# A change to a kernel

A Trainium2 kernel in raw Bass. Each change is traced through the code before it is run; then its result is given, and at the end why.

## The inputs

The reference program's inputs, by name, type and shape:

~~~text
L0_attn_x: float32 [2, 2048, 256]
L0_attn_qkv_w: float32 [256, 768]
L0_attn_qkv_b: float32 [768]
L0_attn_out_w: float32 [256, 256]
L0_attn_out_b: float32 [256]
L0_ffn_g1: float32 [256]
L0_ffn_be1: float32 [256]
L0_ffn_mix_w: float32 [256, 256]
L0_ffn_mix_b: float32 [256]
L0_ffn_g2: float32 [256]
L0_ffn_be2: float32 [256]
L0_ffn_router_w: float32 [256, 8]
L0_ffn_w1: float32 [8, 256, 1024]
L0_ffn_b1: float32 [8, 1024]
L0_ffn_w2: float32 [8, 1024, 256]
L0_ffn_b2: float32 [8, 256]
~~~

## The kernel

This version passes the check below. Parts that the changes do not touch are left out, as marked.

~~~python
import concourse.bass as bass
from concourse import mybir
from contextlib import ExitStack
F32 = mybir.dt.float32
BF16 = mybir.dt.bfloat16
I32 = mybir.dt.int32
U32 = mybir.dt.uint32
ALU = mybir.AluOpType
ACT = mybir.ActivationFunctionType
AX = mybir.AxisListType
B, S, D = 2, 2048, 256
H, HD = 16, 16
E, F = 8, 1024
P = 128
# ... lines 15 to 42 left out
    def sb(self, name, shape, dtype):
        return self.stack.enter_context(self.nc.sbuf_tensor(name, shape, dtype))
    def ps(self, name, shape, dtype=F32):
        return self.stack.enter_context(self.nc.psum_tensor(name, shape, dtype))
    def sem(self, name):
        return self.stack.enter_context(self.nc.semaphore(name))
class Chain:
    def __init__(self, engine, sem, base=0):
        self.engine, self.sem, self.base, self.n = engine, sem, base, 0
# ... lines 52 to 504 left out
def maxima(nc, dram, keep):
    with ExitStack() as stack:
# ... lines 507 to 525 left out
        with nc.Block() as block:
            @block.sync
            def _(sp):
                wide = sp.value_load(keep["wide"][0:1, 0:1], min_val=0, max_val=P)
                with sp.If(wide > 0):
                    sp.wait_ge(keep["stored_mid"][1], 16 * QC)
                    sp.sem_inc(stored, 16)
                    sp.sem_inc(parts_turned, 1)
# ... lines 534 to 620 left out
def norm_scratch(m, name, tiles=GT):
    w = {"stats": m.sb(name + "_stats", [P, tiles, 6], F32),
         "bits": m.sb(name + "_bits", [P, tiles], I32)}
    for n in ("var", "apart", "mean2", "rstd", "shift", "half", "t"):
        w[n] = m.sb(f"{name}_{n}", [P, tiles], F32)
    return {n: t[tuple(slice(None) for _ in t.shape)] for n, t in w.items()}
def load_k(sp, dram, keep, b, q, pieces=range(len(K_ORDER))):
    for n in pieces:
        src = dram["qk"][1][K_ORDER[n], (b * H + q * QUAD) * HD:(b * H + (q + 1) * QUAD) * HD, :]
        sp.dma_start(keep["k_rows"][n * HD:(n + 1) * HD, quad(q), :],
                     src.rearrange("(h w) n -> w h n", w=HD)).then_inc(keep["loaded_k"][q], 16)
def load_q_rows(sp, dram, keep, b, c, q):
    u, cols = q % 2, bass.ds(c * 512, 512)
    for n, part in enumerate(Q_ORDER):
        src = dram["qk"][0][part, (b * H + q * QUAD) * HD:(b * H + (q + 1) * QUAD) * HD, cols]
        sp.dma_start(keep["q_rows"][u][n * HD:(n + 1) * HD, :, :],
                     src.rearrange("(h w) n -> w h n", w=HD)).then_inc(keep["loaded_q"][u], 16)
    sp.dma_start(keep["q_rows"][u][ROWS:ROWS_M, :, :],
                 dram["negmax"][b * H + q * QUAD:b * H + (q + 1) * QUAD, :, cols]
                 .rearrange("h t n -> t h n")).then_inc(keep["loaded_q"][u], 16)
def attend_route_experts(nc, dram, keep):
    PAIR = 2
    BUFFERS = 3
    NG = KT * QUAD // PAIR
    RING = 6
    NB = UNITS * NG
    NR = UNITS * KT
    LEAD = 2 * KT
    JOBS = 10
    OUT_AT = {14: (0, 0), 16: (0, 1), 18: (0, 2), 20: (0, 3), 24: (1, 0), 28: (1, 1), 32: (1, 2), 33: (1, 3)}
    NORM_AT = {54: 0, 56: 1}
    MIX_AT = {60: (0, 0), 62: (0, 1), 64: (0, 2), 65: (0, 3), 68: (1, 0), 72: (1, 1), 76: (1, 2), 80: (1, 3)}
    SENT_AT = {92: 0, 94: 1}
    ROUTER_AT = {97: 0, 98: 4}
    COUNT_AT = 118
    LATE_V_FROM, LATE_V_EVERY = 8, 7
    W1_DMAS = P // 32
    PIECE_DMAS = P // 32 + 1
    with ExitStack() as stack:
        m = Mem(nc, stack)
        k_rows = keep["k_rows"]
        probs_at = BH * KT * HD
        q_at = probs_at + RING * PAIR * 512
        probs = keep["w2_place"][:, probs_at:q_at].rearrange("p (r n) -> p r n", r=RING)
        q_rows = keep["q_rows"]
        v_one = [m.sb(f"at_v{u}", [P, QUAD, KT, 2 * HD], F32) for u in range(2)]
        o_sb = [m.sb(f"at_o{u}", [P, 512], F32) for u in range(2)]
        den = m.sb("at_den", [P, 512], F32)
        heads_T = m.sb("at_heads_T", [P, KC, 512], F32)
        p_s = [m.ps(f"at_s{i}", [P, PAIR * 512]) for i in range(BUFFERS)]
        p_o = m.ps("at_po", [P, 512])
        small = m.ps("at_small", [P, 512])
        out_w = m.sb("rt_out_w", [P, KC, D], F32)
        mix_w = m.sb("rt_mix_w", [P, KC, D], F32)
        router_w = m.sb("rt_router_w", [P, KC, E], F32)
        rows = {n: m.sb("rt_" + n, [P, D], F32) for n in ("out_b", "g1", "be1", "mix_b", "g2", "be2")}
        x_in = m.sb("rt_x_in", [P, GT, D], F32)
        late_xT, w_v = keep["late_xT"], keep["w_v"]
        x1, norm1, x2 = [keep["late"][:, u, :].rearrange("p (a n) -> p a n", a=GT) for u in range(LATE + 1)]
        total = m.sb("rt_total", [P, GT, D], F32)
        sent_rows = m.sb("rt_sent_rows", [P, 2, GT, ROW], F32)
        turned = m.sb("rt_turned", [P, KC, 512], F32)
        w = norm_scratch(m, "rt_ln")
        logit = m.sb("rt_logit", [P, GT, E], F32)
        lmax = m.sb("rt_lmax", [P, GT], F32)
        prob = m.sb("rt_prob", [P, GT, E], F32)
        prob_sum = m.sb("rt_prob_sum", [P, GT], F32)
        top = m.sb("rt_top", [P, GT, 8], F32)
        top_i = m.sb("rt_top_i", [P, GT, 8], U32)
        top_f = m.sb("rt_top_f", [P, 2, GT], F32)
        chosen = m.sb("rt_chosen", [P, 2, GT, E], F32)
        both = m.sb("rt_both", [P, GT, E], BF16)
        place = m.sb("rt_place", [P, GT, E], F32)
        picked = m.sb("rt_picked", [P, 2, GT, E], F32)
        pos_f = m.sb("rt_pos_f", [P, 2, GT], F32)
        pos = m.sb("rt_pos", [P, 2, GT], U32)
        home = m.sb("rt_home", [P, 2, GT], I32)
        iota_e = m.sb("rt_iota_e", [P, E], F32)
        lower = m.sb("rt_lower", [P, P], BF16)
        ones = m.sb("rt_ones", [P, P], BF16)
        zero_rows = m.sb("rt_zero_rows", [P, D], F32)
        pad_home = m.sb("rt_pad_home", [P, E, 2], I32)
        spare = m.sb("rt_spare", [P, 1], F32)
        spare_y = m.sb("ex_spare_y", [P, 1], F32)
        spare_a = m.sb("at_spare_a", [P, 1], F32)
        spare_v = m.sb("rt_spare_v", [P, 1], F32)
        carry = m.sb("rt_carry", [P, E], F32)
        scratch = {"iota_e": iota_e, "iota_t": m.sb("rt_iota_t", [P, EARLY], F32),
                   "tiles_i": m.sb("rt_tiles_i", [P, E], I32), "row": m.sb("rt_row", [P, EARLY], F32),
                   "passed": m.sb("rt_passed", [P, EARLY, E], F32)}
        scratch.update({n: m.sb("rt_" + n, [P, E], F32) for n in ("count", "tiles", "cum", "cum2", "used")})
        FC = F // P
        W1_RING = 3
        XR = SLOT_TILES
        room = keep["place"]
        at_quad, at_v, at_probs = 2 * S, 2 * S * UNITS, 2 * S * UNITS + probs_at
        w1_at = [at_v + BH * KT * HD // 2, at_v + BH * KT * HD // 2 + KC * F, 0]
        w1_now = [room[:, a:a + KC * F].rearrange("p (s n) -> p s n", s=KC) for a in w1_at]
        hT = room[:, KC * F:2 * KC * F].rearrange("p (u s n) -> p u s n", u=2, s=FC)
        w2 = room[:, at_quad:at_quad + E * FC * D].rearrange("p (e s n) -> p e s n", e=E, s=FC)
        b2 = room[:, at_probs:at_probs + E * D].rearrange("p (e n) -> p e n", e=E)
        xT = m.sb("ex_xT", [P, 2, KC, P], F32)
        y_at = at_probs + E * D
        y = room[:, y_at:y_at + 2 * D].rearrange("p (u n) -> p u n", u=2)
        biased = room[:, y_at + 2 * D:y_at + 3 * D]
        rows_now = v_one[0][:, :, :, :].rearrange("p h a w -> p (h a w)")[:, 0:XR * ROW].rearrange("p (r n) -> p r n", r=XR)
        AFTER = GROUPS * NB
        p_h = [p_s[(AFTER - 2 + u) % BUFFERS][:, 0:FC * P].rearrange("p (s n) -> p s n", s=FC) for u in range(2)]
        p_y = [p_s[AFTER % BUFFERS][:, u * 512:u * 512 + D] for u in range(2)]
        p_x = p_o[:, 0:KC * P].rearrange("p (s n) -> p s n", s=KC)
        p_x_first = small[:, :].rearrange("p (t s n) -> p t s n", t=2, s=KC)
        loaded_q = keep["loaded_q"]
        loaded_k = keep["loaded_k"]
        v_ones = m.sem("at_v_ones")
        v_copied = m.sem("at_v_copied")
        scored = m.sem("at_scored")
        exp_done = m.sem("at_exp_done")
        weighed = m.sem("at_weighed")
        o_copied = m.sem("at_o_copied")
        den_ready = m.sem("at_den_ready")
        o_normed = m.sem("at_o_normed")
        repacked = [m.sem(f"at_repacked{u}") for u in range(2)]
        small_done = m.sem("at_small_done")
        small_read = m.sem("at_small_read")
        loaded_w = m.sem("rt_loaded_w")
        loaded_x = m.sem("rt_loaded_x")
        constants_ready = m.sem("rt_constants_ready")
        carry_ready = m.sem("rt_carry_ready")
        step = m.sem("rt_step")
        x_biased = m.sem("rt_x_biased")
        norm1_ready = m.sem("rt_norm1_ready")
        total_ready = m.sem("rt_total_ready")
        x2_ready = m.sem("rt_x2_ready")
        kept = m.sem("rt_kept")
        kept_stored = m.sem("rt_kept_stored")
        norm2_ready = m.sem("rt_norm2_ready")
        doubled = m.sem("rt_doubled")
        shifted = m.sem("rt_shifted")
        router_exp = m.sem("rt_router_exp")
        both_ready = m.sem("rt_both_ready")
        placed = m.sem("rt_placed")
        scattered = m.sem("rt_scattered")
        sent = m.sem("rt_sent")
        padded = m.sem("rt_padded")
        made = m.sem("rt_made")
        ended = m.sem("rt_ended")
        PIECES = NT // GT
        HALF = PIECES // 2
        DVE_FROM = {HALF: 0, HALF + 1: GT, HALF + 2: 0, HALF + 3: 2}
        DVE_ORDER = [g for g in range(HALF, PIECES) if DVE_FROM[g] < GT]
        ACT_ORDER = [g for g in range(HALF, PIECES) if DVE_FROM[g]]
        final = room[:, at_quad:at_quad + NT * D].rearrange("p (a n) -> p a n", a=NT)
        w_final = norm_scratch(m, "cb_ln", NT)
        loaded_sum = [m.sem(f"cb_loaded{g}") for g in range(PIECES)]
        w_halves = [{n: t[:, h * NT // 2:(h + 1) * NT // 2] for n, t in w_final.items()} for h in range(2)]
        step_final = m.sem("cb_step")
        normed_act = m.sem("cb_normed_act")
        normed_dve = m.sem("cb_normed_dve")
        stored = m.sem("cb_stored")
        sums = dram["rows_out"][0:T, :].rearrange("(p a) n -> p a n", p=P)
        out_rows = dram["out"].rearrange("b s c -> (b s) c").rearrange("(p a) n -> p a n", p=P)
        def piece(g):
            return slice(g * GT, (g + 1) * GT)
        planned = m.sem("ex_planned")
        loaded_w2 = m.sem("ex_loaded_w2")
        loaded_w1 = [m.sem(f"ex_loaded_w1_{u}") for u in range(W1_RING)]
        loaded_rows = [m.sem(f"ex_loaded_rows{r}") for r in range(XR)]
        loaded_b2 = m.sem("ex_loaded_b2")
        x_turned = m.sem("ex_x_turned")
        xT_ready = m.sem("ex_xT_ready")
        xT_made = m.sem("ex_xT_made")
        hidden = m.sem("ex_hidden")
        h_ready = m.sem("ex_h_ready")
        y_done = m.sem("ex_y_done")
        y_scaled = m.sem("ex_y_scaled")
        y_ready = m.sem("ex_y_ready")
        added = m.sem("ex_added")
        x_rows = dram["x"].rearrange("b s c -> (b s) c")
        v_all = keep["v_all"]
        identity = keep["identity"]
        STEPS = 3 * LN_STEPS + 19
        LAST = GROUPS - 1
        EARLY_TURNS, TURNS = EARLY // XR, -(-TILES // XR)
        TAIL_TURNS = 3
        FIRST_PIECED = TAIL_TURNS * XR
        TAIL_AT = {3: (14, 16, 18, 20), 4: (24, 28, 32, 33), 9: (54,), 10: (56,), 11: (60, 62, 64, 65),
                   12: (68, 72, 76, 80), 17: (92,), 18: (94,), 19: (97, 98), 26: (118,)}
        SEND_ROUNDS = {0: (3, 5, 8, 10, 13, 15), 1: (18, 21)}
        ROUTER_AFTER, SEND_AFTER = 10, 15
        def slot(i, n):
            return (i * NB + n) % RING
        def scores(i, n):
            return p_s[(i * NB + n) % BUFFERS]
        def rounds_reading(n):
            before = 0 if n >= 0 else NR
            n = n % NB
            return (n // NG) * KT + n % NG // PAIR + 1 - before
        def rounds_at(g):
            if g < 4:
                return {2: (0,), 3: (1,)}.get(g, ())
            return (g // PAIR,) if g % PAIR else ()
        def spread(name):
            return rows[name][:, :].unsqueeze(1).broadcast_to([P, GT, D])
        def as_stored(rows, f):
            return rows[f % KC * P:f % KC * P + P, :].rearrange("(s h n) c -> h n s c", s=KC, n=32)[f // KC, :, :, :]
        def sent_part(n, s):
            return sent_rows[:, n, :, 0:D].rearrange("p a (f s n) -> p s a f n", s=KC, n=32)[:, s, :, :, :]
        def natural(rows, s):
            return rows.rearrange("p a (s f n) -> p s a f n", s=KC, n=32)[:, s, :, :, :]
        def first_job(i):
            return LATE_JOBS + (i - 1) * JOBS
        def late_v(n):
            k, off = divmod(n - LATE_V_FROM, LATE_V_EVERY)
            if off or not 0 <= k < LATE * GT * KC:
                return None
            return k // (GT * KC), k // (2 * KC) % 2, k % (2 * KC)
        with nc.Block() as block:
            @block.sync
            def _(sp):
                def load_q(b, c, q, unit):
                    sp.wait_ge(scored, unit * NG + NG)
                    load_q_rows(sp, dram, keep, b, c, q)
                def repack(unit):
                    if isinstance(unit, int) and unit < 0:
                        return
                    i, q = unit // UNITS, unit % UNITS
                    sp.wait_ge(o_normed, unit + 1)
                    if i:
                        sp.wait_ge(small_done, first_job(i) + 2)
                    for h in range(QUAD):
                        row = (q % 2) * QUAD * HD + h * HD
                        sp.dma_start(heads_T[row:row + HD, q // 2, :], o_sb[q % 2][2 * HD * h:2 * HD * h + HD, :]
                                     ).then_inc(repacked[q % 2], 16)
                def load_x(i):
                    sp.wait_ge(x_biased, i + 1)
                    sp.dma_start(x_in[:, :, :], x_rows[bass.ds(i * 512, 512), :].rearrange("(a p) n -> p a n", p=P)
                                 ).then_inc(loaded_x, 16)
                def keep_sum(i):
                    sp.wait_ge(kept, i + 2)
                    sp.dma_start(dram["rows_out"][bass.ds(i * 512, 512), :].rearrange("(a p) n -> p a n", p=P),
                                 total[:, :, :]).then_inc(kept_stored, 16)
                sp.sem_inc(scored, 2 * NG)
                def load_first_k(q):
                    load_k(sp, dram, keep, 0, q)
                    sp.dma_start(k_rows[ROWS:ROWS_M, quad(q), :], k_rows[ROWS:ROWS_M, quad(0), :]
                                 ).then_inc(loaded_k[q], 16)
                load_first_k(1)
                load_q(0, 0, 1, 1)
                sp.wait_ge(scored, 2 * NG + NG // 2)
                load_first_k(2)
                load_q(0, 0, 2, 2)
                repack(0)
                load_first_k(3)
                load_q(0, 0, 3, 3)
                for dst, src in ((out_w, "out_w"), (mix_w, "mix_w")):
                    sp.dma_start(dst[:, :, :], dram[src].rearrange("(s p) n -> p s n", p=P)).then_inc(loaded_w, 16)
                for f in range(P // 32):
                    sp.dma_start(router_w[32 * f:32 * f + 32, :, :], as_stored(dram["router_w"], f)
                                 ).then_inc(loaded_w, 16)
                repack(1)
# ... lines 881 to 913 left out
                def load_rows(i, r):
                    row = sp.value_load(keep["tile_row"][0:1, bass.ds(i, 1)], min_val=0, max_val=E * REGION - P)
                    if not (isinstance(i, int) and i < XR):
                        sp.wait_ge(added, i * 16 - XR * 16 + 16)
                    sp.dma_start(rows_now[:, r, :], dram["rows_in"][bass.ds(row, P), :]).then_inc(loaded_rows[r], 16)
                def load_w1_as_stored(i, u):
                    e = sp.value_load(keep["tile_expert"][0:1, bass.ds(i, 1)], min_val=0, max_val=E - 1)
                    src = dram["w1"][bass.ds(e, 1), :, :].rearrange("o f n -> (o f) n")
                    if not (isinstance(i, int) and i < W1_RING):
# ... lines 923 to 925 left out
                def load_pieces(i, r):
                    row = sp.value_load(keep["tile_row"][0:1, bass.ds(i, 1)], min_val=0, max_val=E * REGION - P)
                    sp.wait_ge(added, i * 16 - XR * 16 + 16)
# ... lines 929 to 934 left out
                def load_w1(i, u):
                    e = sp.value_load(keep["tile_expert"][0:1, bass.ds(i, 1)], min_val=0, max_val=E - 1)
                    src = dram["w1"][bass.ds(e, 1), :, :].rearrange("o (s p) n -> p (o s) n", p=P)
                    if not (isinstance(i, int) and i < W1_RING):
# ... lines 939 to 988 left out
                def pad(e):
                    end = sp.value_load(keep["ends"][0:1, e:e + 1], min_val=0, max_val=E * REGION - P)
                    sp.dma_start(dram["rows_in"][bass.ds(end, P), 0:D], zero_rows[:, :]).then_inc(padded, 16)
# ... lines 992 to 1006 left out
                sp.wait_ge(added, TILES * 16)
# ... lines 1008 to 1023 left out
            def _(pool):
# ... lines 1025 to 1036 left out
                        pool.wait_ge(norm1_ready, i + 1)
                        nc.gpsimd.tensor_tensor(total[:, :, :], x1[:, :, :], norm1[:, :, :], ALU.add
                                                ).then_inc(total_ready, 1)
                        pool.wait_ge(total_ready, i * 2 + 1)
                        nc.gpsimd.tensor_tensor(total[:, :, :], total[:, :, :], spread("mix_b"), ALU.add
                                                ).then_inc(total_ready, 1)
                        pool.wait_ge(x2_ready, i + 1)
                        nc.gpsimd.tensor_tensor(total[:, :, :], x1[:, :, :], x2[:, :, :], ALU.add
                                                ).then_inc(kept, 1)
                        pool.wait_ge(norm2_ready, i + 1)
                        for s in range(KC):
                            last = nc.gpsimd.tensor_tensor(sent_part(1, s), natural(norm1, s), natural(spread("be2"), s),
                                                           ALU.add)
                        last.then_inc(doubled, 1)
                def send(i, at):
                    if at == 0:
                        pool.wait_ge(placed, i + 1)
                        nc.gpsimd.tensor_tensor(spare[:, :], lmax[:, 0:1], lmax[:, 1:2], ALU.add)
                    n, a = at // GT, at % GT
                    nc.gpsimd.indirect_dma_start(
                        out=dram["rows_in"], in_=sent_rows[:, n, a, :], in_offset=None,
                        out_offset=bass.IndirectOffsetOnAxis(ap=pos[:, n, a:a + 1], axis=0)
                    ).then_inc(scattered, 16)
                def send_beside(i, rounds, first):
                    for k, at_round in enumerate(rounds):
                        pool.wait_ge(weighed, (i + 2) * NR + at_round + LEAD)
                        send(i, first + k)
                def end_sending(i):
                    pool.wait_ge(scattered, (i + 1) * (16 * 2 * GT))
                    pool.sem_inc(sent, 1)
                g = nc.gpsimd
                g.memset(ones[:, :], 1.0).then_inc(constants_ready, 1)
                pool.wait_ge(constants_ready, 1)
                g.affine_select(out=lower[:, :], in_=ones[:, :], compare_op=ALU.is_gt, fill=0.0, base=0,
                                pattern=[[1, P]], channel_multiplier=-1).then_inc(constants_ready, 1)
                g.iota(iota_e[:, :], pattern=[[1, E]], base=0, channel_multiplier=0,
                       allow_small_or_imprecise_dtypes=True).then_inc(constants_ready, 1)
                g.iota(scratch["iota_t"][:, :], pattern=[[1, EARLY]], base=0, channel_multiplier=0,
                       allow_small_or_imprecise_dtypes=True).then_inc(constants_ready, 1)
                g.iota(home[:, :, :], pattern=[[0, 2], [P, GT]], base=0, channel_multiplier=1
                       ).then_inc(constants_ready, 1)
                g.iota(pad_home[:, :, :], pattern=[[P, E], [0, 2]], base=2 * T, channel_multiplier=1
                       ).then_inc(constants_ready, 1)
                g.memset(zero_rows[:, :], 0.0).then_inc(constants_ready, 1)
                pool.wait_ge(constants_ready, 7)
                g.memset(pad_home[:, :, 1:2], 0).then_inc(constants_ready, 1)
                pool.wait_ge(v_ones, 2)
                copy_v(0, (0, 0))
                for q in range(1, UNITS):
                    copy_v(q, (0, q))
                pool.wait_ge(small_read, 1 + LATE_JOBS)
                copy_v(UNITS, (1 // QC, 0))
                pool.wait_ge(loaded_w, 16 * 12)
                pool.sem_inc(kept, 1)
                pool.sem_inc(sent, 1)
                pool.sem_inc(x_biased, 1)
                pool.sem_inc(kept_stored, 16)
                add_bias(0)
                for i in range(1, GROUPS):
                    for q in range(UNITS):
                        if i < LAST or q + 1 < UNITS:
                            copy_v(i * UNITS + q + 1, ((i + (q + 1) // UNITS) // QC, (q + 1) % UNITS))
                        if q == UNITS - 1:
                            add_bias(i)
                        if i >= 2 and q in SEND_ROUNDS:
                            send_beside(i - 2, SEND_ROUNDS[q], 0 if q == 0 else len(SEND_ROUNDS[0]))
                        if i >= 2 and q == 1:
                            end_sending(i - 2)
                        route(i - 1, q)
                def finish(i, r):
                    u = r % 2
                    e = pool.value_load(keep["tile_expert"][0:1, bass.ds(i, 1)], min_val=0, max_val=E - 1)
                    if isinstance(i, int) and i < FIRST_PIECED:
                        pool.wait_ge(x_turned, i + 1)
                    else:
                        pool.wait_ge(xT_made, i - (FIRST_PIECED - 1))
                    nc.gpsimd.tensor_tensor(biased[:, :], b2[:, bass.ds(e, 1), :].rearrange("p o n -> p (o n)"),
                                            rows_now[:, r, D + 1:D + 2].broadcast_to([P, D]), ALU.mult
                                            ).then_inc(y_ready, 1)
                    pool.wait_ge(y_scaled, i + 3)
# ... lines 1117 to 1124 stand in the diff
                        out_offset=bass.IndirectOffsetOnAxis(ap=rows_now[:, r, D:D + 1].bitcast(U32), axis=0),
                        compute_op=ALU.add
                    ).then_inc(added, 16)
                pool.wait_ge(loaded_b2, 16)
                for turn in range(TAIL_TURNS + 1):
                    for r in range(XR):
                        i = turn * XR + r
                        finish(i, r)
                        for group, first in ((LAST - 1, 0), (LAST, SEND_AFTER)):
                            if first <= i < first + GT:
                                send(group, 2 * (i - first))
                                send(group, 2 * (i - first) + 1)
                            if i == first + GT:
                                end_sending(group)
                with pool.Fori(TAIL_TURNS + 1, EARLY_TURNS) as turn:
                    for r in range(XR):
                        finish(turn * XR + r, r)
                pool.wait_ge(planned, 2)
                pool.wait_ge(kept_stored, 16 * (GROUPS + 1))
                with pool.Fori(EARLY_TURNS, TURNS - 1) as turn:
                    for r in range(XR):
                        finish(turn * XR + r, r)
                for i in range((TURNS - 1) * XR, TILES):
                    finish(i, i % XR)
                pool.wait_ge(added, TILES * 16)
            @block.scalar
            def _(act):
                def exponentials(i, routed):
                    for n in range(NB):
                        act.wait_ge(scored, i * NB + n + 1 + 2 * NG)
                        act.wait_ge(weighed, i * NR + rounds_reading(n - RING) + LEAD)
                        nc.scalar.activation(probs[:, slot(i, n), :], scores(i, n)[:, :], ACT.Exp
                                             ).then_inc(exp_done, 1)
                        if routed and n == 104:
                            router(i - 1)
                def router(i):
                    act.wait_ge(shifted, i + 1)
                    nc.scalar.activation(prob[:, :, :], logit[:, :, :], ACT.Exp).then_inc(router_exp, 1)
                def silu(i, r):
                    u = r % 2
                    e = act.value_load(keep["tile_expert"][0:1, bass.ds(i, 1)], min_val=0, max_val=E - 1)
                    act.wait_ge(y_done, i + 1)
                    for fc in range(FC):
                        if fc % (FC // 2) == 0:
                            act.wait_ge(hidden, i * 2 + 1 + fc // (FC // 2))
                        last = nc.scalar.activation(hT[:, u, fc, :], p_h[u][:, fc, :], ACT.Silu,
                                                    bias=keep["b1"][:, bass.ds(e, 1), fc])
                        if fc % (FC // 2) == FC // 2 - 1:
                            last.then_inc(h_ready, 1)
                def copy_xT(i, r):
                    act.wait_ge(x_turned, i + 1)
                    nc.scalar.activation(xT[:, r % 2, :, :], p_x[:, :, :], ACT.Identity).then_inc(xT_ready, 1)
                def scale_y(i, r):
                    u = r % 2
                    act.wait_ge(y_done, i + 3)
                    if not (isinstance(i, int) and i < 2):
                        act.wait_ge(added, i * 16 - 16)
                    nc.scalar.activation(y[:, u, :], p_y[u][:, :], ACT.Identity, scale=rows_now[:, r, D + 1:D + 2]
                                         ).then_inc(y_scaled, 1)
                def tile(turn, r, left):
                    i = turn * XR + r
                    if left > 1:
                        silu(i + 1, (r + 1) % XR)
                    if isinstance(i, int) and i + 3 < FIRST_PIECED:
                        copy_xT(i + 3, (r + 3) % XR)
                    scale_y(i, r)
                nc.scalar.activation(spare_a[:, :], identity[:, 0:1], ACT.Exp)
                exponentials(0, False)
                for i in range(1, GROUPS):
                    exponentials(i, True)
                act.sem_inc(y_scaled, 2)
                act.wait_ge(planned, 1)
                silu(0, 0)
                copy_xT(2, 2)
                for turn in range(TAIL_TURNS):
                    for r in range(XR):
                        tile(turn, r, TILES)
                        if turn * XR + r == ROUTER_AFTER:
                            router(LAST)
                with act.Fori(TAIL_TURNS, EARLY_TURNS - 1) as turn:
                    for r in range(XR):
# ... lines 1206 to 1225 left out
            def _(pe):
# ... lines 1227 to 1337 left out
                def hide(turn, r, i):
                    u, slot = r % 2, r % W1_RING
                    if isinstance(i, int) and i < FIRST_PIECED:
# ... lines 1341 to 1364 left out
                def tile(turn, r, left, between=None):
# ... lines 1366 to 1368 left out
                    if isinstance(i, int) and i == 0:
# ... lines 1370 to 1373 left out
                    if isinstance(i, int) and i + 3 < FIRST_PIECED:
# ... lines 1375 to 1378 left out
                pe.sem_inc(weighed, LEAD)
                pe.sem_inc(o_copied, 1)
                pe.sem_inc(small_read, 1)
                pe.sem_inc(h_ready, 4)
# ... lines 1383 to 1395 left out
                pe.sem_inc(y_done, 2)
# ... lines 1397 to 1410 left out
            def _(dve):
# ... lines 1412 to 1434 left out
                def route(i, steps, job, beside):
# ... lines 1436 to 1472 left out
                    dve.sem_inc(x2_ready, 1)
# ... lines 1474 to 1493 left out
                    dve.sem_inc(shifted, 1)
                    dve.sem_inc(small_read, 1)
# ... lines 1496 to 1527 left out
                    dve.sem_inc(small_read, 1)
# ... lines 1529 to 1539 left out
                dve.sem_inc(doubled, 1)
# ... lines 1541 to 1721 left out
~~~

## The check

Each version is built for the chip and then run in the instruction-level simulator with its race detector on. The run must end, and the outputs must be finite and agree with the reference within bounds. A version can fail by a data race, a semaphore race, a deadlock, NaN or inf, wrong values, a read of memory that it has not written, or a refusal by the build. The simulator fills memory that was never written with NaN and refuses most reads of bytes that still belong to an earlier tile.

## Change 1, to the kernel above

~~~diff
--- before.py
+++ after.py
@@ -1117,8 +1117,8 @@
                     pool.wait_ge(y_ready, i * 2 + 1)
                     nc.gpsimd.tensor_tensor(y[:, u, :], y[:, u, :], biased[:, :], ALU.add).then_inc(y_ready, 1)
                     pool.wait_ge(y_ready, i * 2 + 2)
-                    if not (isinstance(i, int) and i == 0):
-                        pool.wait_ge(added, i * 16)
+                    if not (isinstance(i, int) and i < 2):
+                        pool.wait_ge(added, i * 16 - 16)
                     nc.gpsimd.tensor_tensor(spare_y[:, :], zero_rows[:, 0:1], zero_rows[:, 1:2], ALU.add)
                     nc.gpsimd.indirect_dma_start(
                         out=dram["rows_out"], in_=y[:, u, :], in_offset=None,
~~~

### Trace

1. There is one hunk, in Pool's `finish(i, r)`. The wait ahead of the accumulating scatter changes from `added >= i*16`, skipped for i = 0, to `added >= i*16 - 16`, skipped for i = 0 and 1. It touches semaphore `added`, the source `y[:, u, :]` (u = r % 2), the index column of `rows_now[:, r, ...]`, and DRAM `rows_out`. Shapes, operands and space are unchanged, so nothing new arises for the build.

2. Old counts. Each scatter does `.then_inc(added, 16)`. For i = 1 the wait was 16, for i = 2 it was 32, and for the last tile (TILES-1)*16. Scatter i was issued only after all i earlier scatters had landed, so at most one was in flight and each multiple of 16 named exactly one scatter.

3. New counts. i = 0 has no wait and i = 1 has no wait. i = 2 waits for 16, i = 3 for 32, i = 20 for 304 (19 scatters), and the last for (TILES-2)*16. Scatters i-1 and i may be in flight together.

4. Does another Pool wait hold scatter 1 until scatter 0 lands? `finish(1, 1)` waits `x_turned >= 2`, `y_scaled >= 4`, `y_ready >= 3` and `y_ready >= 4`. `y_scaled` comes from ACT's `scale_y(1, 1)`, whose `added` wait is skipped by `if not (isinstance(i, int) and i < 2)`. The `tensor_tensor` into `spare_y` reads only `zero_rows`, so it waits for no DMA. The sends between tiles increment `scattered`, and `send` waits at most on `placed`. `end_sending` waits on `scattered`, not on `added`. Scatter 0 may therefore still be in flight when scatter 1 goes out.

5. Tile 2 on ACT: `scale_y(2, 2)` waits `y_done >= 5` and `added >= 16`, then rewrites `y[:, 0, :]`, the source of scatter 0. Must the 16 come from scatter 0? Scatters 0 and 1 are both outstanding, each adding 16 to one semaphore. The Trainium skill's DMA page says two DMAs through one engine or queue are not ordered in completion, and that two in flight on one semaphore can fill each other's count. The 16 can thus be scatter 1's, or a mix. The wait has lost its single meaning.

6. Pool's own wait for i = 2, `added >= 16`, has the same two candidates, but it follows `y_scaled >= 5`, which follows ACT's wait. A middle trip, i = 20: `scale_y` waits `added >= 304`, needing scatters 0 to 18, while 18 and 19 may both be in flight. If 19 counts first, `y[:, 0, :]` is overwritten under scatter 18's read. The pattern repeats through the Fori loops.

7. SP's row reuse: `load_rows` waits `added >= i*16 - XR*16 + 16`, that is i-XR+1 scatters. Scatter i-XR reads its index and scale from the same slot `rows_now[:, r, ...]`. If scatter i-XR+1 is in flight as well, its increment can meet this count too. The wait is ambiguous in the same way.

8. DRAM side. The scatter has `compute_op=ALU.add`, which reads a destination and writes it later; a second accumulate landing between loses an addition. Do scatters 0 and 1 name the same rows? Tokens have two experts, so tiles of different experts can share a token, while tiles of one expert hold distinct tokens. The planning that orders tiles is left out. With 2*4096 choices over 8 experts, about 8 tiles of 128 belong to each expert, so adjacent tiles would mostly share an expert if they are laid out by expert. Overlap is then met at an expert boundary, possibly later, and depends on the data. If the detector counts the whole of `rows_out` for each scatter, the race would already stand at tile 1.

9. On that last point, `send` issues several indirect DMAs into `rows_in` on `scattered` with no wait between them, and the base version passes. That suggests indirect writes are not taken as whole-tensor conflicts, though plain scatters may be judged unlike accumulates. Its waiting point, `end_sending`, uses the full count `(i + 1) * (16 * 2 * GT)`, so that pattern gives no cover for the partial count here.

10. Deadlock: thresholds only fall, and the final `added >= TILES*16` is still reached. No hang arises. Accesses stay initialised and in bounds.

11. Weighing: the ambiguity on `added` exists from tile 2 whatever the routing, and is met at `scale_y(2, 2)` and then at Pool's wait. The `rows_out` overlap is real but depends on which tokens neighbouring tiles hold. The forecast is a semaphore race, with a data race on `rows_out` or `y` as the next candidate.

Verdict before the run: it fails with a semaphore race (chance of passing: 9 in 100).

### Result

The version failed with a semaphore race.

~~~text
SemaphoreRace: Pool (I-4982) increments semaphore 231:ex_added from 16 to 32 and is not ordered after SP (I-30705)'s wait for it >= 16, which can be met by Pool (I-4947) (incremented it to 16) and also by this update: on hardware the wait may pass after either.
~~~

## Trying a fix

Step 7 found it: SP's I-30705 is likely `load_rows` at i = XR, whose threshold is 16. Pool's I-4947 and I-4982 are likely scatters 0 and 1. Separate completion semaphores and an ordered `added` are needed; step 8's accumulate hazard limits the overlap to early tiles.

~~~diff
--- before.py
+++ after.py
@@ -796,4 +796,5 @@
         y_ready = m.sem("ex_y_ready")
         added = m.sem("ex_added")
+        landed = [m.sem(f"ex_landed{u}") for u in range(2)]
         x_rows = dram["x"].rearrange("b s c -> (b s) c")
         v_all = keep["v_all"]
@@ -1104,5 +1105,5 @@
                             end_sending(i - 2)
                         route(i - 1, q)
-                def finish(i, r):
+                def finish(i, r, ahead=True):
                     u = r % 2
                     e = pool.value_load(keep["tile_expert"][0:1, bass.ds(i, 1)], min_val=0, max_val=E - 1)
@@ -1118,6 +1119,6 @@
                     nc.gpsimd.tensor_tensor(y[:, u, :], y[:, u, :], biased[:, :], ALU.add).then_inc(y_ready, 1)
                     pool.wait_ge(y_ready, i * 2 + 2)
-                    if not (isinstance(i, int) and i < 2):
-                        pool.wait_ge(added, i * 16 - 16)
+                    if not ahead:
+                        pool.wait_ge(added, i * 16)
                     nc.gpsimd.tensor_tensor(spare_y[:, :], zero_rows[:, 0:1], zero_rows[:, 1:2], ALU.add)
                     nc.gpsimd.indirect_dma_start(
@@ -1125,5 +1126,8 @@
                         out_offset=bass.IndirectOffsetOnAxis(ap=rows_now[:, r, D:D + 1].bitcast(U32), axis=0),
                         compute_op=ALU.add
-                    ).then_inc(added, 16)
+                    ).then_inc(landed[u] if ahead else added, 16)
+                    if ahead and not (isinstance(i, int) and i == 0):
+                        pool.wait_ge(landed[1 - u], i * 8 + 8 * u)
+                        pool.sem_inc(added, 16)
                 pool.wait_ge(loaded_b2, 16)
                 for turn in range(TAIL_TURNS + 1):
@@ -1140,11 +1144,13 @@
                     for r in range(XR):
                         finish(turn * XR + r, r)
+                pool.wait_ge(landed[1], EARLY_TURNS * XR * 8)
+                pool.sem_inc(added, 16)
                 pool.wait_ge(planned, 2)
                 pool.wait_ge(kept_stored, 16 * (GROUPS + 1))
                 with pool.Fori(EARLY_TURNS, TURNS - 1) as turn:
                     for r in range(XR):
-                        finish(turn * XR + r, r)
+                        finish(turn * XR + r, r, False)
                 for i in range((TURNS - 1) * XR, TILES):
-                    finish(i, i % XR)
+                    finish(i, i % XR, False)
                 pool.wait_ge(added, TILES * 16)
             @block.scalar
~~~

Each `landed` semaphore has one scatter in flight, and Pool raises `added` in scatter order, so every wait on it names fixed scatters. After scatter i, Pool waits only for scatter i-1, so no cycle appears. Late tiles run singly because they may share tokens or padding rows. Remaining risks are early tiles sharing a token at an expert boundary, the two added semaphores, and the parity sums, which need an even XR. A pass is somewhat likelier than not. Chance of passing: 66 in 100.

The patched version stopped with an error in the simulator.

~~~text
RuntimeError: Attempt to update semaphore #231 ex_added in software dma but it must start at 0 and instead its value is 576
~~~

### A second try, on top of the first

The run shows the patch fell short: no race was reported before it stopped in the switch to late tiles. The message says a software DMA may use semaphore 231, `ex_added`, only if it starts at 0, and finds 576. That is 36 × 16: Pool's `sem_inc(added, 16)` had counted 36 early tiles, EARLY_TURNS * XR likely being 36. The next scatter, with `ahead` False, was the first DMA to increment `added`. The Trainium skill's DMA page gives the same rule, a dedicated semaphore that is 0 at first DMA use. All scatters must increment `landed`, and only Pool `added`. After late scatter i, Pool must wait for that scatter itself: `i * 8 + 16 - 8 * u`, which is 304 for tile 36 (19 even tiles) and 304 for tile 37 (19 odd tiles).

~~~diff
--- before.py
+++ after.py
@@ -1119,6 +1119,4 @@
                     nc.gpsimd.tensor_tensor(y[:, u, :], y[:, u, :], biased[:, :], ALU.add).then_inc(y_ready, 1)
                     pool.wait_ge(y_ready, i * 2 + 2)
-                    if not ahead:
-                        pool.wait_ge(added, i * 16)
                     nc.gpsimd.tensor_tensor(spare_y[:, :], zero_rows[:, 0:1], zero_rows[:, 1:2], ALU.add)
                     nc.gpsimd.indirect_dma_start(
@@ -1126,6 +1124,9 @@
                         out_offset=bass.IndirectOffsetOnAxis(ap=rows_now[:, r, D:D + 1].bitcast(U32), axis=0),
                         compute_op=ALU.add
-                    ).then_inc(landed[u] if ahead else added, 16)
-                    if ahead and not (isinstance(i, int) and i == 0):
+                    ).then_inc(landed[u], 16)
+                    if not ahead:
+                        pool.wait_ge(landed[u], i * 8 + 16 - 8 * u)
+                        pool.sem_inc(added, 16)
+                    elif not (isinstance(i, int) and i == 0):
                         pool.wait_ge(landed[1 - u], i * 8 + 8 * u)
                         pool.sem_inc(added, 16)
~~~

Both `landed` semaphores start at 0 and only scatters raise them; `added` is raised by Pool alone and still ends at TILES * 16. A late scatter has landed before Pool goes on, so late accumulates stay in order, and Pool waits only for its own DMA, so no cycle arises. The parity counts fit an even XR. What remains is a fault hidden in the late tiles or an early overlap on `rows_out`; a pass is likely. Chance of passing: 82 in 100.

The patched version passed the check.

The pass, not run on a chip, confirms that the patch cures the semaphore race. Early tiles keep the overlap. Late tiles give it up, and wait sooner than the original did. That sharing rows is a late-tile matter was guessed from left-out planning; two neighbouring early accumulates remain unguarded wherever they share a row. "are needed" in the first try is too strong: putting the old wait back would also end the race, without the overlap. "must increment `landed`" is too strong: a fresh semaphore would do. "Pool waits only for its own DMA" holds for the new wait alone: `finish` also waits for `y_scaled`, and by then Pool has counted the i - 1 scatters that `scale_y(i, r)` waits for.

## Why change 1 failed

Among DMA increments on one semaphore, one that a wait did not count is safe only if ordered after that wait or after the increments it counted. The Trainium skill's DMA page gives the reason: DMAs in flight on one semaphore can fill each other's count. Before the change, `pool.wait_ge(added, i * 16)` ordered each scatter after all earlier ones.

A chip would be exposed too: a row slot or `y[:, u, :]` could be rewritten under a scatter. Overlapping accumulating DMAs can lose additions where they touch the same bytes. The iota that fills `home` has a step of 0 over the two choices, so both choices of one token start with the same row; the lines that carry `home` into the sent rows are left out. None of this was run on a chip.

The trace in hindsight. The forecast was right. Step 5 decided it, and step 7 reached the likely reported site. Step 11 names other waits than the report does: "is met at `scale_y(2, 2)` and then at Pool's wait". Those waits are ambiguous by the same reasoning. Step 7 is false in "reads its index and scale": the scatter reads only column D, while D + 1 is read by `scale_y` and by the `biased` multiply. Step 6's use of `y[:, 0, :]` at i = 20 assumes an even XR, which is not printed but fits the passing parity counts. Step 8's tile layout stays a guess. Step 9's "no wait between them" fits the pairs of sends beside the tiles; `send_beside` waits for `weighed` before each send, though not for a DMA. The patched version passed with early scatters allowed to overlap, which speaks against its whole-tensor alternative and for step 9's reading. The lost-addition hazard on `rows_out` is closed for late tiles, where one scatter is in flight; for early tiles the pass covers only the rows that this run's routing chose.

To carry over. When a wait that kept one DMA in flight is loosened, check every waiter on that semaphore, on all engines, for thresholds that the newly overlapping DMA can also meet. For accumulating DMAs, check as well whether they can name the same rows. A semaphore must also stand at 0 when a software DMA first increments it.
